# A change to a kernel

A Trainium2 kernel in raw Bass. Each change is traced through the code before it is run; then its result is given, and at the end why.

## The inputs

From the reference program:

~~~python
kernel_name = 'mk_decoder_preln_d1_seqx_r8_0a733c'
~~~

The reference program's inputs, by name, type and shape:

~~~text
x: float32 [32, 64, 512]
ctx_4096: float32 [32, 64, 512]
pos_BxS2: int32 [32, 64]
mask_BxSxS2_ik0: int32 [32, 64, 64]
L0_attn_w_q: float32 [512, 512]
L0_attn_w_k: float32 [512, 512]
L0_attn_w_v: float32 [512, 512]
L0_attn_w_o: float32 [512, 512]
L0_xattn_Wq: float32 [512, 4096]
L0_xattn_Wk: float32 [512, 1024]
L0_xattn_Wv: float32 [512, 1024]
L0_xattn_Wo: float32 [4096, 512]
L0_ffn_gate: float32 [8, 16]
L0_ffn_kernel: float32 [512, 512]
L0_ffn_bias: float32 [512]
L0_ffn_lora_A: float32 [16, 32, 512]
L0_ffn_lora_B: float32 [16, 512, 32]
L0_ffn_lora_A_shared: float32 [32, 512]
L0_ffn_lora_B_shared: float32 [512, 32]
~~~

## The kernel

This version passes the check below. Parts that the changes do not touch are left out, as marked.

~~~python
import numpy as np
import concourse.bass as bass
from concourse import mybir
F32 = mybir.dt.float32
F32R = mybir.dt.float32r
I32 = mybir.dt.int32
ALU = mybir.AluOpType
ACT = mybir.ActivationFunctionType
AX = mybir.AxisListType
P = 128
BATCH, SEQ, HIDDEN = 32, 64, 512
TOKENS = BATCH * SEQ
TILES = TOKENS // P
BLOCK = 512
NB = TOKENS // BLOCK
TPB = BLOCK // P
KC = HIDDEN // P
EPS = 1e-5
H1, D1 = 32, 16
HPG1 = P // D1
G1 = H1 // HPG1
SETS = 2
# ... lines 23 to 28 left out
LB, NLORA, RANK = 8, 16, 32
NPC = P // RANK
NCH = NLORA // NPC
def need(engine, semaphore, value):
    if not isinstance(value, int) or value > 0:
        engine.wait_ge(semaphore, value)
# ... lines 35 to 38 left out
def product3(nc, out, chunks, before=lambda c: None):
# ... lines 40 to 44 left out
        mm = nc.tensor.matmul(out, ll, rh, start=False, stop=(c == last))
# ... lines 46 to 60 left out
    def sb(self, name, shape, dt=F32):
        return self.stack.enter_context(self.nc.sbuf_tensor(self.prefix + name, shape, dt))
    def ps(self, name, shape=(P, 512)):
        return self.stack.enter_context(self.nc.psum_tensor(self.prefix + name, list(shape), F32))
# ... lines 65 to 70 left out
        self.index, self.parts = index, parts
# ... lines 72 to 77 left out
    def finish_vector(self, nc, dve, part=0):
        tiles, first = self.parts[part], self.var_base + self.before(part)
        cols = slice(tiles[0], tiles[-1] + 1)
# ... lines 81 to 88 left out
    def finish_scalar(self, nc, act, part=0):
        cols = slice(self.parts[part][0], self.parts[part][-1] + 1)
# ... lines 91 to 97 left out
        tr = nc.tensor.transpose(out[:, c * P:(c + 1) * P], src[:, c * P:(c + 1) * P], ident[:, :])
# ... lines 99 to 103 left out
class KeysAndValues:
    def __init__(self, nc, m, base, banks, x, norm1, ident, drams, wv1_hi, wv1_lo):
# ... lines 106 to 109 left out
        def sb(name, at, shape, dt=F32):
            return nc.alloc_sbuf_tensor_at("p1_" + name, shape, dt, offset=base + at)
# ... lines 112 to 124 left out
        ps_r, ps_k, ps_v = banks
# ... lines 126 to 136 left out
        part_hi, ready = {w: m.sem(f"p1_part_hi_{w}") for w in "kv"}, {w: m.sem(f"p1_ready_{w}") for w in "kv"}
        c_part, c_ready = m.sem("p1_c_part"), m.sem("p1_c_ready")
        k_done, v_done, k_terms, k_added, v_copied = (m.sem("p1_" + n) for n in ("k_done", "v_done", "k_terms", "k_added", "v_copied"))
        k_stored, v_stored = [m.sem(f"p1_k_stored{i}") for i in range(2)], [m.sem(f"p1_v_stored{i}") for i in range(2)]
        wv1_in, wv1_part, wv1_ready = (m.sem("p1_" + n) for n in ("wv1_in", "wv1_part", "wv1_ready"))
        self.k_stored, self.tables_out, self.v_done, self.c_ready = k_stored, tables_out, v_done, c_ready
# ... lines 143 to 266 left out
        def vector(dve, extra):
# ... lines 268 to 270 left out
            def value_weights_lo(n):
                h, c = n // KC, n % KC
                dve.wait_ge(part_hi["v"], n + 1)
                cols = slice(h * BLOCK, (h + 1) * BLOCK)
                nc.vector.tensor_tensor(w_lo["v"][:, c, cols], raw["v"][:, c, cols], w_hi["v"][:, c, cols], ALU.subtract).then_inc(ready["v"], 1)
            def key_weights_lo(i):
                dve.wait_ge(part_hi["k"], i + 1)
                cols = slice(i * D2, (i + 1) * D2)
                nc.vector.tensor_tensor(w_lo["k"][:, :, cols], raw["k"][:, :, cols], w_hi["k"][:, :, cols], ALU.subtract).then_inc(ready["k"], 1)
# ... lines 280 to 282 left out
            def rotate(b, i):
# ... lines 284 to 288 left out
                rotate_terms(nc, ps_k[i % 2], cos_t[:, ds(b * BLOCK, BLOCK)], sin_t[:, ds(b * BLOCK, BLOCK)], k_out[i % 2], rb[i % 2]).then_inc(k_terms, 1)
            def first():
# ... lines 291 to 315 left out
        def tensor(pe, extra):
            def keys(b, i, before=lambda c: None):
                need(pe, k_terms, b * KVH + i - 1)
                cols = slice(i * D2, (i + 1) * D2)
                product3(nc, ps_k[i % 2][:, :], [(w_hi["k"][:, c, cols], w_lo["k"][:, c, cols], c_hi[b % 2][:, c, :], c_lo[b % 2][:, c, :])
                                                 for c in range(KC)], before).then_inc(k_done, 1)
            def values(b, i):
                need(pe, v_copied, i - TPB + 1 if b == 0 and i < TPB + 2 else b * KVH + i - 1)
                t, h = i % TPB, i // TPB
                tile, cols = slice(t * P, (t + 1) * P), slice(h * BLOCK, (h + 1) * BLOCK)
                product3(nc, values_bank(b, i)[:, :], [(c_hi[b % 2][:, c, tile], c_lo[b % 2][:, c, tile], w_hi["v"][:, c, cols], w_lo["v"][:, c, cols])
                                                 for c in range(KC)]).then_inc(v_done, 1)
            def first_values():
                for c in range(KC):
                    pe.wait_ge(c_ready, c + 1)
                    pe.wait_ge(ready["v"], c + 1)
                    for i in range(TPB):
# ... lines 333 to 336 left out
                        mm = nc.tensor.matmul(out, cl, wh, start=False, stop=(c == KC - 1))
                        if c == KC - 1:
                            mm.then_inc(v_done, 1)
            def first():
# ... lines 341 to 349 left out
                pe.wait_ge(row_in, 16 * TILES)
                for n in range(2 * NB):
                    blk, part = n // 2, n % 2
                    need(pe, row_copied, n - 1)
                    for t in range(TPB):
                        tr = nc.tensor.transpose(ps_r[part][:, t * P:(t + 1) * P], rows(blk * TPB + t)[:, part * D2:(part + 1) * D2], ident[:, :])
                    tr.then_inc(row_turned, 1)
# ... lines 357 to 364 left out
            blocks(first, body)
        self.sync, self.gpsimd, self.scalar, self.vector, self.tensor = sync, gpsimd, scalar, vector, tensor
def self_attention(nc, stack_type, x, norm1, norm2, ident, wv_dram, wq_dram, wk_dram, wo_dram, heads_dram, first_drams):
    with stack_type() as stack:
        m = Memory(nc, stack, "p3_")
# ... lines 370 to 380 stand in the diff
        raw = {w: m.sb(f"raw_{w}", [P, KC, P]) for w in "qk"}
        w_hi = {w: m.sb(f"w{w}_hi", [P, KC, P], F32R) for w in "qk"}
        w_lo = {w: m.sb(f"w{w}_lo", [P, KC, P], F32R) for w in "qk"}
# ... lines 384 to 407 stand in the diff
        part_hi = {w: m.sem(f"part_hi_{w}") for w in "qko"}
        ready = {w: m.sem(f"ready_{w}") for w in "qko"}
        heads_in, zeroed = m.sem("heads_in"), m.sem("zeroed")
        done = {"q": m.sem("q_done"), "k": m.sem("k_done")}
        q_spread, k_spread = m.sem("q_spread"), m.sem("k_spread")
# ... lines 413 to 423 stand in the diff
            return it % NB
        def value_parts(it, r, j):
            g, tiles = group_of(it), slice(block_of(it) * TPB, (block_of(it) + 1) * TPB)
            src = v1[r * SEQ:(r + 1) * SEQ, tiles, g * P:(g + 1) * P].rearrange("p t (c j d) -> p t c j d", j=2, d=D1)
            dst = v_x[it % 2][j * SEQ:(j + 1) * SEQ, :, :, j * D1:(j + 1) * D1].rearrange("p (t r) c d -> p t r c d", r=2)
            return dst[:, :, r, :, :], src[:, :, :, j, :]
        @block.sync
        def _(sp):
            kv.sync(sp)
            sp.dma_start(heads[:, :], heads_dram).then_inc(heads_in, 16)
# ... lines 434 to 440 left out
        def split_hi(act, w, g, after, count):
            need(act, raw_in[w], (g + 1) * 16)
            need(act, after, count)
            dst, src = (wo_hi[:, :], wo_raw[:, :]) if w == "o" else (w_hi[w][:, :, :], raw[w][:, :, :])
            nc.scalar.activation(dst, src, ACT.Copy).then_inc(part_hi[w], 1)
        def split_lo(dve, w, g):
            need(dve, part_hi[w], g + 1)
            if w == "o":
                sub = nc.vector.tensor_tensor(wo_lo[:, :], wo_raw[:, :], wo_hi[:, :], ALU.subtract)
            else:
                sub = nc.vector.tensor_tensor(w_lo[w][:, :, :], raw[w][:, :, :], w_hi[w][:, :, :], ALU.subtract)
            sub.then_inc(ready[w], 1)
        @block.tensor
        def _(pe):
# ... lines 455 to 503 stand in the diff
                need(pe, ready["o"], group_of(it) + 1)
                need(pe, y_added, it * 2 + t // 2)
                product3(nc, ps_y[:, t % 2, :], [(o_hi[:, t * P:(t + 1) * P], o_lo[:, t * P:(t + 1) * P],
                                                  wo_hi[:, :], wo_lo[:, :])]).then_inc(y_done, 1)
            def turn_tile(t):
                need(pe, xn_ready, t + 1)
                need(pe, tile_lo, t - 1)
                for c in range(KC):
                    tr = nc.tensor.transpose(ps_t[t % 2][:, c * P:(c + 1) * P], xn[t % 2][:, c * P:(c + 1) * P], ident[:, :])
                tr.then_inc(transposed, 1)
            def values(t):
# ... lines 515 to 518 left out
                product3(nc, ps_v[t % 2][:, :], [(xt_hi[:, c, tile], xt_lo[:, c, tile], wv_hi[:, c, :], wv_lo[:, c, :])
                                                 for c in range(KC)]).then_inc(v_done, 1)
# ... lines 521 to 525 left out
            for t in range(TILES):
                if 0 < t < TILES - 1:
                    turn_tile(t + 1)
                values(t)
                if t == 8:
                    project("q", 0)
                if t == 9:
                    project("k", 0)
# ... lines 534 to 588 stand in the diff
            def tile_parts_hi(t):
                need(act, transposed, t + 1)
                need(act, kv.wv1_ready, KC)
                nc.scalar.activation(xt_hi[:, :, t * P:(t + 1) * P], ps_t[t % 2].rearrange("p (c n) -> p c n", c=KC), ACT.Copy).then_inc(tile_hi, 1)
            def copy_values(t):
                need(act, v_done, t + 1)
                nc.scalar.activation(v1[:, t, :], ps_v[t % 2][:, :], ACT.Copy).then_inc(v_copied, 1)
            def beside_values(b, i):
                if b == NB - 1 and i == 0:
                    norm1.finish_scalar(nc, act)
                if b == NB - 1 and i == KVH - 1:
                    tile_parts_hi(0)
                    tile_parts_hi(1)
            kv.scalar(act, beside_values)
            for t in range(1, TILES):
                if t > 1:
                    tile_parts_hi(t)
# ... lines 606 to 669 stand in the diff
                need(dve, y_added, it * 2 + pair)
                xs = x[:, first:first + 2, :]
                nc.vector.tensor_tensor(xs, ps_y[:, :, :], xs, ALU.add).then_inc(y_added, 1)
                if group_of(it) == G1 - 1:
                    need(dve, y_added, it * 2 + pair + 1)
                    for t in range(2):
                        norm2.collect(nc, first + t)
            def normalise_tile(t):
                need(dve, transposed, t - 1)
                norm1.apply(nc, xn[t % 2][:, :], t).then_inc(xn_ready, 1)
# ... lines 680 to 689 left out
            kv.vector(dve, beside_values)
            need(dve, kv.tables_out, 16 * 2 * NB)
            need(dve, kv.k_stored[0], 16 * NB * KVH // 2)
            for t in range(TILES):
                if 0 < t < TILES - 1:
                    normalise_tile(t + 1)
# ... lines 696 to 747 stand in the diff
                pool.wait_ge(v_placed, it + 1)
            kv.gpsimd(pool)
            need(pool, kv.v_done, NB * KVH)
            for buffer in v_x:
# ... lines 752 to 764 stand in the diff
        SCALE = 1.0 / float(np.sqrt(np.float32(D2)))
        ITS, H = KVH * NB, HPG2
        PAIR, UT = 2, TPB // 2
        UB = UT * P // SEQ
        SETS = PAIR * UB
        HALVES = 2 * ITS
        base = nc.sbuf_base
# ... lines 772 to 784 left out
        pn = [m.sb(f"pn{i}", [P, SETS, SEQ]) for i in range(2)]
        xn = [pn[i].rearrange("p j k -> p (j k)") for i in range(2)]
        pt_hi, pt_lo = (m.sb(n, [P, UT, H * SEQ], F32R) for n in ("pt_hi", "pt_lo"))
        mx, total, inv = (m.sb(n, [P, SETS]) for n in ("mx", "total", "inv"))
        o_hi, o_lo = (m.sb(n, [P, UT, H, 2, SEQ], F32R) for n in ("o_hi", "o_lo"))
        ps_s, ps_p = m.ps("ps_s"), m.ps("ps_p")
        ps_q, ps_o, ps_y = ([m.ps(f"{n}{i}") for i in range(2)] for n in ("ps_q", "ps_o", "ps_y"))
        ps_t = ps_o
# ... lines 793 to 798 left out
        s_done, s_bound, s_max, s_shifted = m.sem("s_done"), m.sem("s_bound"), m.sem("s_max"), m.sem("s_shifted")
        p_exp, p_sum, p_inv, p_norm, p_turned = (m.sem(n) for n in ("p_exp", "p_sum", "p_inv", "p_norm", "p_turned"))
        pt_part, pt_ready = m.sem("pt_part"), m.sem("pt_ready")
        pv_done, out_hi, out_lo, y_done, y_added = (m.sem(n) for n in ("pv_done", "out_hi", "out_lo", "y_done", "y_added"))
        def projections_over(engine):
            engine.wait_ge(q_done, ITS * H)
            engine.wait_ge(q_terms, ITS * H)
# ... lines 806 to 813 left out
        def _(sp):
# ... lines 815 to 827 left out
            for r in range(2):
                sp.dma_start(bound[r * SEQ:(r + 1) * SEQ, :, :].bitcast(I32), mask_dram).then_inc(mask_in, 16)
# ... lines 830 to 840 left out
        def split_q_hi(act, g, h):
            need(act, raw_in["q"][h % 2], (2 * g + h // 2 + 1) * 16)
            need(act, q_done, (g * NB - 1) * H + h + 1)
            nc.scalar.activation(w_hi["q"][h][:, :], raw["q"][h % 2][:, :], ACT.Copy).then_inc(part_hi["q"], 1)
# ... lines 845 to 847 left out
        def split_o_hi(act, g, h):
            need(act, raw_in["o"][h], (g + 1) * 16)
            need(act, y_done, g * NB * TPB)
            nc.scalar.activation(w_hi["o"][h][:, :], raw["o"][h][:, :], ACT.Copy).then_inc(part_hi["o"], 1)
# ... lines 852 to 855 left out
        def _(pe):
# ... lines 857 to 863 left out
            def scores(n):
# ... lines 865 to 876 left out
                mm.then_inc(s_done, 1)
            def turn(n):
                need(pe, p_norm, n + 1)
                need(pe, pt_ready, n)
                for t in range(UT):
                    for pair in range(PAIR):
                        i = t * PAIR + pair
                        tr = nc.tensor.transpose(ps_p[:, i * P:(i + 1) * P],
                                                 pn[n % 2][:, pair * UB + 2 * t:pair * UB + 2 * t + 2, :].rearrange("p b k -> p (b k)"), ident[:, :])
                tr.then_inc(p_turned, 1)
            def mix(n):
                it, half = n // 2, n % 2
                need(pe, v_ready, it + 1)
                need(pe, pt_ready, n + 1)
                need(pe, out_lo, n)
                for t in range(UT):
                    tile = slice((half * UT + t) * P, (half * UT + t + 1) * P)
                    for i, (v, pt) in enumerate(((v_hi, pt_hi), (v_hi, pt_lo), (v_lo, pt_hi))):
                        for r in range(2):
                            rows = slice(r * SEQ, (r + 1) * SEQ)
                            mm = nc.tensor.matmul(ps_o[r][:, t * H * SEQ:(t + 1) * H * SEQ], v[rows, tile], pt[rows, t, :],
                                                  start=(i == 0), stop=(i == 2))
                mm.then_inc(pv_done, 1)
            def output(n, t):
                if n < 0:
                    return
                need(pe, out_lo, n + 1)
                need(pe, ready["o"], 4 * (n // 2 // NB) + H)
                need(pe, y_added, n * UT + t - 1)
                for h in range(H):
                    oh, ol = (o[:, t, h, :, :].rearrange("p r q -> p (r q)") for o in (o_hi, o_lo))
                    nc.tensor.matmul(ps_y[t][:, :], oh, w_hi["o"][h][:, :], start=(h == 0), stop=False)
                    nc.tensor.matmul(ps_y[t][:, :], oh, w_lo["o"][h][:, :], start=False, stop=False)
                    mm = nc.tensor.matmul(ps_y[t][:, :], ol, w_hi["o"][h][:, :], start=False, stop=(h == H - 1))
                mm.then_inc(y_done, 1)
# ... lines 912 to 980 left out
            def exponentials(n):
                if n >= HALVES:
                    return
                need(act, s_shifted, n + 1)
                need(act, p_norm, n)
                nc.scalar.activation(p[:, :, :], s[:, :, :], ACT.Exp, scale=SCALE).then_inc(p_exp, 1)
# ... lines 987 to 990 left out
            def outputs_hi(n):
                if n < 0:
                    return
                need(act, pv_done, n + 1)
                need(act, y_done, n * UT)
                for r in range(2):
                    nc.scalar.activation(o_hi[:, :, :, r, :], ps_o[r][:, :].rearrange("p (t h q) -> p t h q", t=UT, h=H), ACT.Copy).then_inc(out_hi, 1)
# ... lines 998 to 1066 left out
            def invert(n):
                need(dve, p_exp, n + 1)
                nc.vector.tensor_reduce(total[:, :], p[:, :, :], AX.X, ALU.add).then_inc(p_sum, 1)
                need(dve, p_sum, n + 1)
                need(dve, p_norm, n)
                nc.vector.reciprocal(inv[:, :], total[:, :]).then_inc(p_inv, 1)
# ... lines 1073 to 1083 left out
            def outputs_lo(n):
                if n < 0:
                    return
                for r in range(2):
                    need(dve, out_hi, 2 * n + r + 1)
                    d = nc.vector.tensor_tensor(o_lo[:, :, :, r, :], ps_o[r][:, :].rearrange("p (t h q) -> p t h q", t=UT, h=H),
                                                o_hi[:, :, :, r, :], ALU.subtract)
                d.then_inc(out_lo, 1)
            def add(n, t):
                if n < 0:
                    return
                g, tile = output_of(n)
                need(dve, y_done, n * UT + t + 1)
                nc.vector.tensor_tensor(x[:, tile + t, :], ps_y[t][:, :], x[:, tile + t, :], ALU.add).then_inc(y_added, 1)
                if g == KVH - 1:
                    need(dve, y_added, n * UT + t + 1)
                    norm3.collect(nc, tile + t)
# ... lines 1101 to 1184 left out
            def normalise_p(n):
                need(pool, p_inv, n + 1)
                need(pool, p_turned, n - 1)
                nc.gpsimd.tensor_tensor(pn[n % 2][:, :, :], p[:, :, :], inv[:, :].unsqueeze(2).broadcast_to([P, SETS, SEQ]),
                                        ALU.mult).then_inc(p_norm, 1)
# ... lines 1190 to 1222 left out
class LoraLinear:
    BYTES = 96 * 1024
    def __init__(self, nc, m, base, banks, dead, x, norm3, ident, drams):
        self.nc, self.dead, self.x, self.norm3, self.ident = nc, dead, x, norm3, ident
# ... lines 1227 to 1231 left out
        def sb(name, shape, dt=F32):
            size = 4 * int(np.prod(shape[1:]))
            t = nc.alloc_sbuf_tensor_at("p5_" + name, shape, dt, offset=base + self.used)
            self.used += size
            return t
# ... lines 1237 to 1242 left out
        self.gate, self.eye = sb("gate", [P, NCH, LB]), sb("eye", [P, RANK])
# ... lines 1244 to 1258 left out
        self.ps_a, self.ps_t, self.ps_r, self.ps_y = banks
        self.ps_b = self.ps_a
        self.loads = {n: m.sem("lora_" + n + "_in") for n in ("pick", "la", "lb", "shared", "w")}
        self.zeroed, self.picked, self.w_part, self.w_ready = (m.sem("lora_" + n) for n in ("zeroed", "picked", "w_part", "w_ready"))
# ... lines 1263 to 1268 left out
        self.y_done, self.y_added, self.biased = (m.sem("lora_" + n) for n in ("y_done", "y_added", "biased"))
# ... lines 1270 to 1293 left out
        for part in (*self.b_hi, *self.b_lo):
# ... lines 1295 to 1338 left out
        for part in (self.a_hi, self.a_lo):
            self.nc.vector.memset(part[:, :, :].bitcast(F32), 0.0).then_inc(self.zeroed, 1)
    def picks(self, dve):
        dve.wait_ge(self.loads["pick"], 16 * (NPC + 1))
        for k in range(NCH):
            self.nc.vector.tensor_tensor(self.pick[:, k, :, :], self.gate[:, k, :].unsqueeze(2).broadcast_to([P, LB, RANK]),
                                         self.eye[:, :].unsqueeze(1).broadcast_to([P, LB, RANK]), ALU.mult).then_inc(self.picked, 1)
# ... lines 1346 to 1348 left out
    def shared_parts_lo(self, dve):
        dve.wait_ge(self.zeroed, 6)
# ... lines 1351 to 1379 left out
    def add(self, dve, n):
        for t in self.tiles(n):
            u = t % self.GT
            need(dve, self.y_done, t + 1)
            need(dve, self.biased, t + 1)
            need(dve, self.stored[u], n * 16)
            self.nc.vector.tensor_tensor(self.y[u][:, :], self.ps_y[u][:, :], self.x[:, t, :], ALU.add).then_inc(self.y_added, 1)
    def combine_a(self, pe):
        pe.wait_ge(self.picked, NCH)
        pe.wait_ge(self.loads["la"], 16)
        for c in range(KC):
            need(pe, self.a_copied, c - 1)
            for k in range(NCH):
                mm = self.nc.tensor.matmul(self.ps_a[c % 2][:, 0:LB * RANK], self.la[:, k, c * P:(c + 1) * P],
                                           self.pick[:, k, :, :].rearrange("p b r -> p (b r)"), start=(k == 0), stop=(k == NCH - 1))
            mm.then_inc(self.a_done, 1)
    def combine_b(self, pe):
        pe.wait_ge(self.loads["lb"], 16)
        for half in range(LB // NPC):
            need(pe, self.a_copied, KC - 1 + half)
            for k in range(NCH):
                mm = self.nc.tensor.matmul(self.ps_b[half][:, :], self.pick[:, k, half * NPC:(half + 1) * NPC, :].rearrange("p b r -> p (b r)"),
                                           self.lb[:, k, :], start=(k == 0), stop=(k == NCH - 1))
            mm.then_inc(self.bm_done, 1)
    def turn(self, pe, n):
        for t in self.tiles(n):
            need(pe, self.xn_ready, t + 1)
            need(pe, self.tile_lo, t - 1)
            transpose_chunks(self.nc, self.ps_t[t % self.GT], self.xn[t % self.GT], self.ident).then_inc(self.transposed, 1)
# ... lines 1409 to 1417 left out
    def linear(self, pe, n):
        q = n % 2
        need(pe, self.w_ready, 1)
        for t in self.tiles(n):
# ... lines 1422 to 1433 left out
            self.nc.tensor.matmul(self.ps_y[u][:, :], self.r_lo[:, tile], bh, start=False, stop=True).then_inc(self.y_done, 1)
def decoder_layer(nc, stack_type, x, ctx, pos, mask, wq1, wk1, wv1, wo1, wq2, wk2, wv2, wo2, gate, wf, bias, la, lb, las, lbs,
# ... lines 1436 to 1438 left out
    with stack_type() as stack:
# ... lines 1440 to 1444 left out
        xs, ident = m.sb("x_sb", [P, TILES, HIDDEN]), m.sb("ident", [P, P])
# ... lines 1446 to 1448 left out
        norm1 = Norm(buffers, semaphores, 0, (whole,), 0, 0)
        norm2 = Norm(buffers, semaphores, 1, (whole,), TILES + 1, 1)
        norm3 = Norm(buffers, semaphores, 2, (range(rest), range(rest, TILES)), 2 * (TILES + 1), 2)
        Norm.x = xs
        self_attention(nc, stack_type, xs, norm1, norm2, ident, wv1.rearrange(by_chunk, p=P), wq1.rearrange(by_chunk, p=P),
                       wk1.rearrange(by_chunk, p=P), wo1, heads_c,
                       (x.rearrange(by_tile, p=P), ident_c, pos, table_c, ctx.rearrange(by_chunk, p=P), wk2.rearrange(by_chunk, p=P),
                        wv2.rearrange(by_chunk, p=P), k_scr, v_scr, cos_scr, sin_scr))
        with stack_type() as inner:
            mi = Memory(nc, inner, "b_")
            bound = mi.sb("bound", [P, BATCH, SEQ])
            cross_attention(nc, stack_type, xs, norm2, norm3, bound, ident, mask.rearrange("(b q) k -> q b k", q=SEQ), cos_scr, sin_scr,
                            wq2.rearrange(by_chunk, p=P), wo2, k_scr, v_scr,
                            (gate, eye_c, la.rearrange("(k q) n -> q k n", q=P), lb.rearrange("(k q) n -> q k n", q=P),
                             las.rearrange(by_chunk, p=P), lbs, wf.rearrange(by_chunk, p=P), bias, out.rearrange(by_tile, p=P)))
def rotary_table():
    inv_freq = (np.float32(1.0) / np.power(np.float32(10000.0), np.arange(0, D2, 2, dtype=np.float32) / np.float32(D2))).astype(np.float32)
# ... lines 1466 to 1471 stand in the diff
    from contextlib import ExitStack
    a = {k: np.asarray(v) for k, v in inputs.items()}
    arrays = {
        "x": a["x"].reshape(TOKENS, HIDDEN),
# ... lines 1476 to 1482 stand in the diff
        "la": a["L0_ffn_lora_A"].reshape(NLORA * RANK, HIDDEN),
# ... lines 1484 to 1491 stand in the diff
    nc = bacc.Bacc("TRN2", target_bir_lowering=False, num_devices=1)
    given, args = {}, []
    for name, value in arrays.items():
        value = np.ascontiguousarray(value)
        dt = mybir.dt.uint32 if name == "pos" else mybir.dt.from_np(value.dtype)
        if name == "pos":
            value = value.view(np.uint32)
# ... lines 1499 to 1504 left out
~~~

## The check

Each version is built for the chip and then run in the instruction-level simulator with its race detector on. The run must end, and the outputs must be finite and agree with the reference within bounds. A version can fail by a data race, a semaphore race, a deadlock, NaN or inf, wrong values, a read of memory that it has not written, or a refusal by the build. The simulator fills memory that was never written with NaN and refuses most reads of bytes that still belong to an earlier tile.

## Change 1, to the kernel above

~~~diff
--- before.py
+++ after.py
@@ -370,11 +370,10 @@
         SCALE = 1.0 / float(np.sqrt(np.float32(D1)))
         ITS = G1 * NB
         BB = BLOCK // SEQ
-        UNITS, UB = 2, BB // 2
-        PARTS, PB = 4, BB // 4
-        UNITS_ALL, PARTS_ALL = ITS * UNITS, ITS * PARTS
-        ROWS, SPAN = 2, P // 2
-        COLS, PCOLS = ROWS * UB * SETS, ROWS * PB * SETS
+        ROWS, SPAN = 4, P // 4
+        HALF_ROWS, HALVES = ROWS // 2, 2
+        PARTS, PB = 4, BB // 2
+        COLS = ROWS * BB
         base = nc.sbuf_base
         xt_hi, xt_lo = m.sb("xt_hi", [P, KC, TOKENS], F32R), m.sb("xt_lo", [P, KC, TOKENS], F32R)
         v1 = m.sb("v1", [P, TILES, HIDDEN])
@@ -384,24 +383,26 @@
         wo_raw = m.sb("wo_raw", [P, HIDDEN])
         wo_hi, wo_lo = m.sb("wo_hi", [P, HIDDEN], F32R), m.sb("wo_lo", [P, HIDDEN], F32R)
         q_x = [m.sb(f"q_x{i}", [P, BB, SETS, SEQ]) for i in range(2)]
-        k_x = [m.sb(f"k_x{i}", [P, BB, SETS, SEQ]) for i in range(2)]
+        k_x = [m.sb(f"k_x{i}", [P, BLOCK]) for i in range(2)]
         v_x = [m.sb(f"v_x{i}", [P, BB, HPG1 // 2, 2 * D1]) for i in range(2)]
-        s, p = m.sb("s", [P, COLS, SEQ]), m.sb("p", [P, COLS, SEQ])
-        pn = [m.sb(f"pn{i}", [P, PCOLS, SEQ]) for i in range(2)]
-        pt = [m.sb(f"pt{i}", [P, ROWS * PB, P]) for i in range(2)]
+        s = m.sb("s", [P, ROWS, BB * SEQ])
+        pn = m.sb("pn", [P, HALVES * BB, 2, SEQ])
+        spare = m.sb("spare", [P, 1024])
         assert nc.sbuf_base == base + 154 * 1024
         wv_hi, wv_lo = (m.sb(n, [P, KC, HIDDEN], F32R) for n in ("wv_hi", "wv_lo"))
+        p = nc.alloc_sbuf_tensor_at("p3_p", [P, ROWS, BB * SEQ], F32, offset=base + 154 * 1024)
+        pt = nc.alloc_sbuf_tensor_at("p3_pt", [P, HALVES * BB, P], F32, offset=base + 162 * 1024)
         xn_at = nc.sbuf_base
         o_hi, o_lo = m.sb("o_hi", [P, BLOCK], F32R), m.sb("o_lo", [P, BLOCK], F32R)
         xn = [nc.alloc_sbuf_tensor_at(f"p3_xn{i}", [P, HIDDEN], F32, offset=xn_at + 4 * HIDDEN * i) for i in range(2)]
         assert xn_at == base + 170 * 1024 and nc.sbuf_base == xn_at + 2 * 4 * HIDDEN
         mx, total, inv = (m.sb(n, [P, COLS]) for n in ("mx", "total", "inv"))
-        heads = m.sb("heads", [P, 2 * SETS])
+        heads = m.sb("heads", [P, SETS])
         ps_qk, ps_o = m.ps("ps_qk"), m.ps("ps_o")
-        ps_p = [m.ps(f"ps_p{i}") for i in range(2)]
-        ps_s = m.ps("ps_s", (P, ROWS, UB * SETS * SEQ))
+        ps_s = m.ps("ps_s", (P, ROWS, BB * SEQ))
         ps_y = m.ps("ps_y", (P, 2, HIDDEN))
-        ps_t, ps_v = [ps_y[:, i, :] for i in range(2)], [ps_o, ps_p[0]]
+        ps_t, ps_v = [ps_y[:, i, :] for i in range(2)], [ps_o, ps_qk]
+        ps_p = [ps_qk, ps_o, ps_s[:, 0, :], ps_s[:, 1, :]]
         xn_ready, transposed, tile_hi, tile_lo = (m.sem(n) for n in ("xn_ready", "transposed", "tile_hi", "tile_lo"))
         v_done, v_copied = m.sem("v_done"), m.sem("v_copied")
         raw_in = {w: m.sem(f"raw_in_{w}") for w in "qko"}
@@ -413,11 +414,11 @@
         s_done, s_max, s_shifted = m.sem("s_done"), m.sem("s_max"), m.sem("s_shifted")
         p_exp, p_sum, p_inv, p_norm, p_turned, pt_copied = (m.sem(n) for n in ("p_exp", "p_sum", "p_inv", "p_norm", "p_turned", "pt_copied"))
         v_placed, v_moved, pv_done, out_hi, out_lo, y_done, y_added = (m.sem(n) for n in ("v_placed", "v_moved", "pv_done", "out_hi", "out_lo", "y_done", "y_added"))
-        kv = KeysAndValues(nc, m, base, ([ps_y[:, i, :] for i in range(2)], [ps_s[:, i, :] for i in range(2)], [ps_qk, ps_p[1]]), x, norm1, ident,
+        kv = KeysAndValues(nc, m, base, (ps_t, [ps_s[:, i, :] for i in range(2)], [ps_s[:, i, :] for i in range(2, 4)]), x, norm1, ident,
                            first_drams[:7] + (wv_dram,) + first_drams[7:], wv_hi, wv_lo)
         block = stack.enter_context(nc.Block())
         def projection_bank(w, it):
-            return ps_p[1] if w == "k" and it < 2 else ps_qk
+            return ps_s[:, 2 * it + "qk".index(w), :] if it < 2 else ps_qk
         def group_of(it):
             return it // NB
         def block_of(it):
@@ -455,49 +456,48 @@
             def project(w, it):
                 need(pe, ready[w], group_of(it) + 1)
                 need(pe, tile_lo, min((it + 1) * TPB, TILES))
-                if it < 2:
-                    need(pe, {"q": q_spread, "k": k_spread}[w], it)
-                elif w == "k":
+                if it > 1 and w == "k":
                     need(pe, q_spread, it)
-                else:
-                    need(pe, k_spread, it + 1)
+                    need(pe, v_copied, TILES)
+                elif it > 1:
+                    need(pe, pt_copied, (it - 2) * PARTS + 1)
                 tokens = slice(block_of(it) * BLOCK, (block_of(it) + 1) * BLOCK)
                 product3(nc, projection_bank(w, it)[:, :], [(w_hi[w][:, c, :], w_lo[w][:, c, :], xt_hi[:, c, tokens], xt_lo[:, c, tokens])
                                            for c in range(KC)]).then_inc(done[w], 1)
-            def scores(n):
-                it, first = n // UNITS, n % UNITS * UB
-                need(pe, q_spread, it + 1)
-                need(pe, k_spread, it + 1)
-                need(pe, s_shifted, n)
-                for b in range(UB):
+            def scores(it):
+                need(pe, q_spread, max(it + 1, 2))
+                need(pe, k_spread, max(it + 1, 2))
+                need(pe, s_shifted, it * HALVES)
+                need(pe, pt_copied, (it - 1) * PARTS)
+                for b in range(BB):
                     for r in range(ROWS):
                         rows = slice(r * SPAN, (r + 1) * SPAN)
-                        mm = nc.tensor.matmul(ps_s[:, r, b * SETS * SEQ:(b + 1) * SETS * SEQ],
-                                              q_x[it % 2][rows, first + b, :, :].rearrange("p e q -> p (e q)"),
-                                              k_x[it % 2][rows, first + b, :, :].rearrange("p m k -> p (m k)"), start=True, stop=True)
+                        mm = nc.tensor.matmul(ps_s[:, r, b * SEQ:(b + 1) * SEQ], q_x[it % 2][rows, b, :, :].rearrange("p e q -> p (e q)"),
+                                              k_x[it % 2][rows, b * SEQ:(b + 1) * SEQ], start=True, stop=True)
                 mm.then_inc(s_done, 1)
-            def turn(j):
-                need(pe, p_norm, j + 1)
-                need(pe, pt_copied, j - 1)
-                need(pe, k_spread, 2)
-                need(pe, v_copied, TILES)
-                for i in range(ROWS * PB):
-                    tr = nc.tensor.transpose(ps_p[j % 2][:, i * P:(i + 1) * P], pn[j % 2][:, 2 * i:2 * i + 2, :].rearrange("p m k -> p (m k)"),
-                                             ident[:, :])
-                tr.then_inc(p_turned, 1)
-            def mix(j):
-                it, u = j // PARTS, j % PARTS
-                need(pe, pt_copied, j + 1)
-                if u == 0:
-                    need(pe, v_placed, it + 1)
-                    need(pe, v_moved, it + 1)
-                    need(pe, out_lo, it)
-                for i in range(PB):
-                    b = u * PB + i
+            def turn(it):
+                for u in range(PARTS):
+                    need(pe, p_norm, it * PARTS + u + 1)
+                    if u == 0:
+                        need(pe, k_spread, min(it + 2, ITS))
+                    elif u == 1:
+                        need(pe, out_lo, it)
+                    else:
+                        need(pe, s_shifted, min((it + 1) * HALVES + 1, ITS * HALVES))
+                    for i in range(PB):
+                        tr = nc.tensor.transpose(ps_p[u][:, i * P:(i + 1) * P], pn[:, u * PB + i, :, :].rearrange("p j k -> p (j k)"),
+                                                 ident[:, :])
+                    tr.then_inc(p_turned, 1)
+            def mix(it):
+                need(pe, pt_copied, (it + 1) * PARTS)
+                need(pe, v_placed, it + 1)
+                need(pe, v_moved, it + 1)
+                need(pe, out_lo, it)
+                for b in range(BB):
                     for c in range(HPG1 // 2):
-                        r, e = c // SETS, c % SETS
+                        h, e = c // SETS, c % SETS
                         mm = nc.tensor.matmul(ps_o[c * 2 * D1:(c + 1) * 2 * D1, b * SEQ:(b + 1) * SEQ], v_x[it % 2][:, b, c, :],
-                                              pt[j % 2][:, r * PB + i, e * SEQ:(e + 1) * SEQ], start=True, stop=True)
+                                              pt[:, h * BB + b, e * SEQ:(e + 1) * SEQ], start=True, stop=True)
                 mm.then_inc(pv_done, 1)
             def output(it, t):
                 need(pe, out_lo, it + 1)
@@ -534,55 +534,59 @@
                 if t == 10:
                     project("q", 1)
                 if t == 11:
+                    project("k", 1)
+                if t == 12:
                     scores(0)
-                if t == 12:
-                    project("k", 1)
-                if t == 13:
-                    scores(1)
-            for n in range(UNITS_ALL):
-                it, w = n // UNITS, n % UNITS
-                if n > 0:
-                    mix(2 * n - 2)
-                    mix(2 * n - 1)
-                turn(2 * n)
-                turn(2 * n + 1)
-                if n + 2 < UNITS_ALL:
-                    scores(n + 2)
-                if it + 2 < ITS:
-                    project("kq"[w], it + 2)
-                if it > 0:
-                    output(it - 1, 2 * w)
-                    output(it - 1, 2 * w + 1)
-            mix(PARTS_ALL - 2)
-            mix(PARTS_ALL - 1)
-            for t in range(TPB):
-                output(ITS - 1, t)
+            for it in range(1, ITS + 2):
+                if it < ITS:
+                    scores(it)
+                if it + 1 < ITS:
+                    project("k", it + 1)
+                if it > 1:
+                    output(it - 2, 0)
+                    output(it - 2, 1)
+                if it <= ITS:
+                    turn(it - 1)
+                if it + 1 < ITS:
+                    project("q", it + 1)
+                if it > 1:
+                    output(it - 2, 2)
+                    output(it - 2, 3)
+                if it <= ITS:
+                    mix(it - 1)
         @block.scalar
         def _(act):
             def spread_q(it):
                 need(act, done["q"], it + 1)
-                need(act, s_done, (it - 1) * UNITS)
+                need(act, s_done, it - 1)
                 for e in range(SETS):
                     c = nc.scalar.activation(q_x[it % 2][:, :, e, :], projection_bank("q", it)[:, :].rearrange("p (b q) -> p b q", q=SEQ), ACT.Copy,
                                              scale=heads[:, e:e + 1])
                 c.then_inc(q_spread, 1)
-            def spread_k(it):
+            def copy_k(it):
                 need(act, done["k"], it + 1)
-                need(act, s_done, (it - 1) * UNITS)
-                for j in range(SETS):
-                    c = nc.scalar.activation(k_x[it % 2][:, :, j, :], projection_bank("k", it)[:, :].rearrange("p (b q) -> p b q", q=SEQ), ACT.Copy,
-                                             scale=heads[:, SETS + j:SETS + j + 1])
-                c.then_inc(k_spread, 1)
-            def exponentials(n):
-                need(act, s_shifted, n + 1)
-                need(act, p_norm, n * 2)
-                nc.scalar.activation(p[:, :, :], s[:, :, :], ACT.Exp, scale=SCALE).then_inc(p_exp, 1)
-            def copy_turned(j):
-                need(act, p_turned, j + 1)
-                need(act, pv_done, j - 1)
-                nc.scalar.activation(pt[j % 2].rearrange("p i q -> p (i q)"), ps_p[j % 2][:, :], ACT.Copy).then_inc(pt_copied, 1)
+                need(act, s_done, it - 1)
+                nc.scalar.activation(k_x[it % 2][:, :], projection_bank("k", it)[:, :], ACT.Copy).then_inc(k_spread, 1)
+            def exponentials(it, h):
+                need(act, s_shifted, it * HALVES + h + 1)
+                need(act, p_norm, (it - 1) * PARTS + (h + 1) * HALVES)
+                need(act, v_done, TILES)
+                rows = slice(h * HALF_ROWS, (h + 1) * HALF_ROWS)
+                nc.scalar.activation(p[:, rows, :], s[:, rows, :], ACT.Exp, scale=SCALE).then_inc(p_exp, 1)
+            def copy_turned(it, u):
+                need(act, p_turned, it * PARTS + u + 1)
+                need(act, pv_done, it)
+                nc.scalar.activation(pt[:, u * PB:(u + 1) * PB, :].rearrange("p i q -> p (i q)"), ps_p[u][:, :], ACT.Copy).then_inc(pt_copied, 1)
+            def move_values(it):
+                need(act, pv_done, it - 1)
+                need(act, zeroed, 2)
+                need(act, v_copied, min((it + 1) * TPB, TILES))
+                for r in range(2):
+                    dst, src = value_parts(it, r, 1 - r)
+                    c = nc.scalar.activation(dst, src, ACT.Copy)
+                c.then_inc(v_moved, 1)
             def outputs_hi(it):
-                need(act, pv_done, (it + 1) * PARTS)
+                need(act, pv_done, it + 1)
                 need(act, transposed, TILES)
                 need(act, y_done, it * TPB)
                 nc.scalar.activation(o_hi[:, :], ps_o[:, :], ACT.Copy).then_inc(out_hi, 1)
@@ -606,64 +610,66 @@
                 copy_values(t - 1)
                 if 3 <= t < 6:
                     split_hi(act, "qko"[t - 3], 0, done["q"], 0)
-                if t == 9:
+                if t == 7:
+                    move_values(0)
+                if t == 10:
                     act.wait_ge(heads_in, 16)
                     spread_q(0)
+                    copy_k(0)
                 if t == 11:
-                    spread_k(0)
+                    spread_q(1)
                 if t == 12:
-                    spread_q(1)
-                if t == 14:
-                    exponentials(0)
-                    spread_k(1)
+                    copy_k(1)
             copy_values(TILES - 1)
-            exponentials(1)
-            for n in range(UNITS_ALL):
-                it, w = n // UNITS, n % UNITS
+            exponentials(0, 0)
+            exponentials(0, 1)
+            for it in range(1, ITS + 2):
                 g, b = group_of(it), block_of(it)
-                if w == 0 and it > 0:
-                    outputs_hi(it - 1)
-                copy_turned(2 * n)
-                copy_turned(2 * n + 1)
-                if w == 0 and b == 1 and g > 0:
-                    split_hi(act, "o", g, y_done, (it - 1) * TPB)
-                if n + 2 < UNITS_ALL:
-                    exponentials(n + 2)
-                if it + 2 < ITS:
-                    if w == 0:
-                        spread_k(it + 2)
-                    else:
-                        spread_q(it + 2)
-                if w == 1 and b == NB - 3 and g + 1 < G1:
-                    split_hi(act, "k", g + 1, done["k"], it + 3)
-                if w == 0 and b == NB - 2 and g + 1 < G1:
+                if it > 1:
+                    outputs_hi(it - 2)
+                if b == 2 and 0 < g < G1:
+                    split_hi(act, "o", g, y_done, (it - 2) * TPB)
+                if it < ITS:
+                    move_values(it)
+                if it + 1 < ITS:
+                    copy_k(it + 1)
+                if it < ITS:
+                    exponentials(it, 0)
+                if it <= ITS:
+                    for u in range(3):
+                        copy_turned(it - 1, u)
+                if it < ITS:
+                    exponentials(it, 1)
+                if it <= ITS:
+                    copy_turned(it - 1, 3)
+                if b == NB - 2 and g + 1 < G1:
+                    split_hi(act, "k", g + 1, done["k"], it + 2)
+                if it + 1 < ITS:
+                    spread_q(it + 1)
+                if b == NB - 2 and g + 1 < G1:
                     split_hi(act, "q", g + 1, done["q"], it + 2)
-            outputs_hi(ITS - 1)
         @block.vector
         def _(dve):
-            def shift(n):
-                sc = ps_s.rearrange("p r (j k) -> p (r j) k", k=SEQ)
-                need(dve, s_done, n + 1)
-                nc.vector.tensor_reduce(mx[:, :], sc, AX.X, ALU.max).then_inc(s_max, 1)
+            def half(tensor, h):
+                return tensor[:, h * HALF_ROWS:(h + 1) * HALF_ROWS, :].rearrange("p r (b k) -> p (r b) k", k=SEQ)
+            def shift(it, h):
+                n, cols = it * HALVES + h, slice(h * COLS // HALVES, (h + 1) * COLS // HALVES)
+                need(dve, s_done, it + 1)
+                nc.vector.tensor_reduce(mx[:, cols], half(ps_s, h), AX.X, ALU.max).then_inc(s_max, 1)
                 need(dve, s_max, n + 1)
-                need(dve, p_exp, n)
-                nc.vector.tensor_tensor(s[:, :, :], sc, mx[:, :].unsqueeze(2).broadcast_to([P, COLS, SEQ]),
+                need(dve, p_exp, n - 1)
+                nc.vector.tensor_tensor(half(s, h), half(ps_s, h), mx[:, cols].unsqueeze(2).broadcast_to([P, COLS // HALVES, SEQ]),
                                         ALU.subtract).then_inc(s_shifted, 1)
-            def invert(n):
+            def invert(it, h):
+                n, cols = it * HALVES + h, slice(h * COLS // HALVES, (h + 1) * COLS // HALVES)
                 need(dve, p_exp, n + 1)
-                nc.vector.tensor_reduce(total[:, :], p[:, :, :], AX.X, ALU.add).then_inc(p_sum, 1)
+                nc.vector.tensor_reduce(total[:, cols], half(p, h), AX.X, ALU.add).then_inc(p_sum, 1)
                 need(dve, p_sum, n + 1)
-                need(dve, p_norm, n * 2)
-                nc.vector.reciprocal(inv[:, :], total[:, :]).then_inc(p_inv, 1)
+                need(dve, p_norm, (it - 1) * PARTS + (h + 1) * HALVES)
+                nc.vector.reciprocal(inv[:, cols], total[:, cols]).then_inc(p_inv, 1)
             def outputs_lo(it):
                 need(dve, out_hi, it + 1)
                 nc.vector.tensor_tensor(o_lo[:, :], ps_o[:, :], o_hi[:, :], ALU.subtract).then_inc(out_lo, 1)
-            def move_values(it):
-                need(dve, pv_done, (it - 1) * PARTS)
-                need(dve, v_copied, min((it + 1) * TPB, TILES))
-                for r in range(2):
-                    c = nc.vector.tensor_copy(*value_parts(it, r, 1 - r))
-                c.then_inc(v_moved, 1)
             def add(it, pair):
                 first = block_of(it) * TPB + 2 * pair
                 need(dve, y_done, it * TPB + 2 * pair + 2)
@@ -696,52 +702,44 @@
                 tile_parts_lo(t)
                 if 3 <= t < 6:
                     split_lo(dve, "qko"[t - 3], 0)
-                if t == 6:
-                    dve.wait_ge(zeroed, 2)
-                    move_values(0)
-                if t == 13:
-                    shift(0)
-            shift(1)
-            invert(0)
-            for n in range(UNITS_ALL):
-                it, w = n // UNITS, n % UNITS
+                if t >= TILES - 2:
+                    shift(0, t - TILES + 2)
+            invert(0, 0)
+            invert(0, 1)
+            for it in range(1, ITS + 2):
                 g, b = group_of(it), block_of(it)
-                if w == 0 and it > 1:
-                    add(it - 2, 1)
-                if w == 1 and it > 0:
-                    add(it - 1, 0)
-                if w == 0 and it > 0:
-                    outputs_lo(it - 1)
-                if n + 1 < UNITS_ALL:
-                    invert(n + 1)
-                if w == 0 and b == 1 and g > 0:
+                if it > 2:
+                    add(it - 3, 1)
+                if it > 1:
+                    outputs_lo(it - 2)
+                if b == 2 and 0 < g < G1:
                     split_lo(dve, "o", g)
-                if n + 2 < UNITS_ALL:
-                    shift(n + 2)
-                if w == 1 and it + 1 < ITS:
-                    move_values(it + 1)
-                if w == 1 and b == NB - 3 and g + 1 < G1:
+                if b == NB - 1 and g + 1 < G1:
+                    split_lo(dve, "q", g + 1)
+                if it < ITS:
+                    shift(it, 0)
+                    shift(it, 1)
+                if it > 1:
+                    add(it - 2, 0)
+                if it < ITS:
+                    invert(it, 0)
+                    invert(it, 1)
+                if b == NB - 2 and g + 1 < G1:
                     split_lo(dve, "k", g + 1)
-                if w == 0 and b == NB - 2 and g + 1 < G1:
-                    split_lo(dve, "q", g + 1)
-            add(ITS - 2, 1)
-            outputs_lo(ITS - 1)
-            add(ITS - 1, 0)
             add(ITS - 1, 1)
         @block.gpsimd
         def _(pool):
-            def normalise_p(j):
-                n, h = j // 2, j % 2
-                need(pool, p_inv, n + 1)
-                need(pool, p_turned, j - 1)
-                part = p.rearrange("p (r j) k -> p r j k", r=ROWS)[:, :, h * PB * SETS:(h + 1) * PB * SETS, :]
-                scale = inv.rearrange("p (r j) -> p r j", r=ROWS)[:, :, h * PB * SETS:(h + 1) * PB * SETS]
-                nc.gpsimd.tensor_tensor(pn[j % 2].rearrange("p (r j) k -> p r j k", r=ROWS), part,
-                                        scale.unsqueeze(3).broadcast_to([P, ROWS, PB * SETS, SEQ]), ALU.mult).then_inc(p_norm, 1)
+            def normalise_p(it, u):
+                h, first = u // 2, u % 2 * PB
+                need(pool, p_inv, it * HALVES + h + 1)
+                need(pool, p_turned, (it - 1) * PARTS + u + 1)
+                part = p.rearrange("p r (b k) -> p r b k", k=SEQ)[:, h * HALF_ROWS:(h + 1) * HALF_ROWS, first:first + PB, :]
+                scale = inv.rearrange("p (r b) -> p r b", r=ROWS)[:, h * HALF_ROWS:(h + 1) * HALF_ROWS, first:first + PB]
+                nc.gpsimd.tensor_tensor(pn[:, u * PB:(u + 1) * PB, :, :].rearrange("p b j k -> p j b k"), part,
+                                        scale.unsqueeze(3).broadcast_to([P, HALF_ROWS, PB, SEQ]), ALU.mult).then_inc(p_norm, 1)
             def place_values(it):
-                need(pool, pv_done, (it - 1) * PARTS)
+                need(pool, pv_done, it - 1)
                 need(pool, v_copied, min((it + 1) * TPB, TILES))
-                need(pool, p_norm, it * PARTS)
                 for r in range(2):
                     c = nc.gpsimd.tensor_copy(*value_parts(it, r, r))
                 c.then_inc(v_placed, 1)
@@ -752,13 +750,11 @@
                 nc.gpsimd.memset(buffer[:, :, :, :], 0.0).then_inc(zeroed, 1)
             pool.wait_ge(zeroed, 2)
             place_values(0)
-            normalise_p(0)
-            normalise_p(1)
-            for n in range(1, UNITS_ALL):
-                normalise_p(2 * n)
-                normalise_p(2 * n + 1)
-                if n % UNITS == 1 and n // UNITS + 1 < ITS:
-                    place_values(n // UNITS + 1)
+            for it in range(ITS):
+                for u in range(PARTS):
+                    normalise_p(it, u)
+                if it + 1 < ITS:
+                    place_values(it + 1)
 def cross_attention(nc, stack_type, x, norm2, norm3, bound, ident, mask_dram, cos_scr, sin_scr, wq_dram, wo_dram, k_scr, v_scr, linear_drams):
     with stack_type() as stack:
         m = Memory(nc, stack, "p4_")
@@ -1466,6 +1462,8 @@
     angle = np.arange(MAX_POS, dtype=np.float32)[:, None] * inv_freq[None, :]
     cos, sin = np.cos(angle).astype(np.float32), np.sin(angle).astype(np.float32)
     return np.concatenate([cos, cos, sin, -sin], axis=1)
+def by_row_groups(w):
+    return w.reshape(HIDDEN, G1, 2, SETS, 2, D1).transpose(0, 1, 2, 4, 3, 5).reshape(HIDDEN, HIDDEN)
 def kernel(**inputs):
     import concourse.bacc as bacc
     from concourse.bass_utils import run_bass_kernel_spmd
@@ -1476,7 +1474,7 @@
         "ctx": a["ctx_4096"].reshape(TOKENS, HIDDEN).T,
         "pos": a["pos_BxS2"].reshape(TILES, P).T,
         "mask": a["mask_BxSxS2_ik0"].reshape(TOKENS, SEQ),
-        "wq1": a["L0_attn_w_q"].T, "wk1": a["L0_attn_w_k"].T, "wv1": a["L0_attn_w_v"].T, "wo1": a["L0_attn_w_o"].T,
+        "wq1": by_row_groups(a["L0_attn_w_q"].T), "wk1": by_row_groups(a["L0_attn_w_k"].T), "wv1": a["L0_attn_w_v"].T, "wo1": a["L0_attn_w_o"].T,
         "wq2": a["L0_xattn_Wq"], "wk2": a["L0_xattn_Wk"], "wv2": a["L0_xattn_Wv"], "wo2": a["L0_xattn_Wo"],
         "gate": a["L0_ffn_gate"].T.reshape(NCH, NPC, LB).transpose(1, 0, 2),
         "wf": a["L0_ffn_kernel"], "bias": a["L0_ffn_bias"].reshape(1, HIDDEN),
@@ -1484,8 +1482,7 @@
         "lb": a["L0_ffn_lora_B"].transpose(0, 2, 1).reshape(NLORA * RANK, HIDDEN),
         "las": a["L0_ffn_lora_A_shared"].T, "lbs": a["L0_ffn_lora_B_shared"].T,
         "ident_c": np.eye(P, dtype=np.float32),
-        "heads_c": np.repeat(np.tile(np.concatenate([np.repeat(np.eye(SETS, dtype=np.float32), SETS, axis=0),
-                                                     np.tile(np.eye(SETS, dtype=np.float32), (SETS, 1))], axis=1), (2, 1)), D1, axis=0),
+        "heads_c": np.repeat(np.tile(np.eye(SETS, dtype=np.float32), (HPG1 // SETS, 1)), D1, axis=0),
         "eye_c": np.tile(np.eye(RANK, dtype=np.float32), (NPC, 1)),
         "table_c": rotary_table(),
     }
~~~

### Trace

1. Hunks in order:
   - Sizes: ROWS=4, SPAN=32, PARTS=4, PB=4, HALVES=2, COLS=32, ITS=16.
   - SBUF: `k_x` unmasked; `s`, `pn` resized; a new `spare`; `p` and `pt` placed over `wv_hi`/`wv_lo`; `heads` is [P,2].
   - PSUM: `ps_qk`, `ps_o`, `ps_s` (4 banks), `ps_y` (2 banks). `ps_p = [ps_qk, ps_o, ps_s[0], ps_s[1]]`, `ps_v = [ps_o, ps_qk]`.
   - `kv` takes its banks from `ps_t` and `ps_s`; first projections go to `ps_s`, later ones to `ps_qk`.
   - PE: `project`, `scores`, `turn`, `mix` and their loop.
   - ScalarE: `copy_k`, half-wise exponentials, `copy_turned`, `move_values`.
   - VectorE: half-wise `shift` and `invert`, loop reordered. Pool: `normalise_p` per part.
   - Host: `by_row_groups` on wq1/wk1, and a new `heads_c`.

2. Space. In KiB: xt 64, v1 32, raw/w_hi/w_lo 12, wo 6, q_x 8, k_x 4, v_x 8, s 8, pn 8, spare 4. The sum is 154, so the assert holds. `p` covers 154–162 and `pt` 162–170, exactly under `wv_hi`/`wv_lo`, and `xn_at` is 170 as asserted. PSUM totals 1+1+4+2 = 8 banks.

3. Does writing `p` hit live `wv_hi`? `need(act, v_done, TILES)` in `exponentials` makes all 16 value products finish first, and `pt` is written only downstream of that. Those bytes are dead by then. The internal offsets of `kv` are left out, so the moved `v_x` cannot be compared with them.

4. Head layout. Columns of a group were (h,e,j,d) and become (h,j,e,d). Row group r = 2h+j then holds e=0,1 in 16-row pieces, and `heads[:, e]` is one where (p//16)%2 == e, so masked q times plain k picks one head. `pn[:, h*8+b, j, k]` takes `p[:, 2h+j, b, k]`; u*PB = 8h+first agrees. The transpose gives (j,k) by (e,q). `mix` uses c = 2h+e with value head 2c+j, which is the original order, so unpermuted v and wo match. The values are right.

5. Row tiles in `scores`. Row group r writes only `ps_s[:, r, ...]`, its own bank, at K=32 and start partitions 0/32/64/96. The Trainium skill's PSUM page forbids different row tiles in one bank at once; four separate banks satisfy it.

6. First projections. q0, k0, q1, k1 land in banks 0, 1, 2, 3 of `ps_s`. Could `scores(0)` overwrite one before it is copied? It waits `max(it + 1, 2)` = 2 on both `q_spread` and `k_spread`, so all four copies are done. No deadlock: PE t=12 needs `copy_k(1)` at ScalarE t=12, whose `tile_parts_hi(12)` needs `turn_tile(12)`, issued at PE t=11.

7. `ps_qk`, first trip. PE loop it=1 issues `scores(1)`, then `project("k", 2)`, then `turn(0)`. The projection waits `q_spread >= 2` and `v_copied >= 16`, then writes `ps_qk` and raises done["k"] to 3. Its reader is ScalarE's `copy_k(2)`, which waits done["k"] >= 3 and raises `k_spread` from 2 to 3. Next, `turn(0)` at u=0 writes `ps_p[0]`, the same bank, after `need(pe, p_norm, 1)` and `need(pe, k_spread, min(it + 2, ITS))`, that is 2. Is 2 enough? It is reached after `copy_k(0)` and `copy_k(1)`, at t=12 of the tile loop. It says nothing about `copy_k(2)`.

8. Another path that could order it: p_norm >= 1 comes from `normalise_p(0,0)`, from `invert(0,0)`, from `exponentials(0,0)`, which ScalarE issues before its it loop and so before `copy_k(2)`. `scores(1)` waited s_shifted >= 2, from shifts of it=0, and pt_copied >= 0. The u=0 transposes have no other wait. PE program order only puts them after the projection's writes, not after ScalarE's read. Nothing closes the gap.

9. Middle trip, it=2: `scores(2)`, `project("k",3)`, `output(0,0)`, `output(0,1)`, `turn(1)`. The turn needs k_spread >= 3, but `copy_k(3)` makes it 4. The outputs wait out_lo >= 1, from `outputs_hi(0)`, which ScalarE issues before `copy_k(3)`; p_norm >= 5 comes from `exponentials(1,0)` of it=1. Still unordered. Last trips: `turn(13)` waits 15 while `copy_k(15)` makes 16, unordered; `turn(14)` waits 16, with no projection left, which is sound. So `turn(j)` follows k projection j+2, whose copy needs count j+3; the printed count is one short on trips j=0 to 13.

10. The other bank waits. `project("k", it)` needs q_spread >= it, so q of it-1 has left `ps_qk`. `project("q", it)` needs pt_copied (it-2)*4+1, the u=0 copy of `turn(it-2)`: sound. u=1 into `ps_o` waits out_lo >= it: sound. u=2,3 into `ps_s` 0,1 wait for the first half-shift of the next scores, which frees both. `scores(it)` waits pt_copied (it-1)*4, so the turned parts are copied out.

11. Deadlock in the steady loop. At it=1 ScalarE `exponentials(1,0)` needs p_norm 2 (Pool, no turn needed) and s_shifted 3, from `shift(1,0)` after `scores(1)` and p_exp 1. `copy_turned(0,0..2)` precedes `exponentials(1,1)`; turn u=2 needs only s_shifted 3. Weight splits: k at it=2 waits done["k"] 4, reached at PE it=2, before `project("k",4)` at it=3. For it=6, o waits y_done 16, reached at PE it=5. No cycle appears.

12. `move_values` on ScalarE waits zeroed, pv_done it-1 and v_copied; its buffers alternate by it%2, and `mix` waits v_moved. Half buffers `s`, `p`, `inv` are held by p_exp n-1 and p_norm thresholds of the matching half. These are ordered.

13. Forecast: the build should go through and the loop should not stall. The first fault should be the missing order between `copy_k(2)` reading `ps_qk` and the transposes of `turn(0)` writing it. The skill treats such a pair in one bank and quadrant as a collision. Wrong scores would follow from it, but the unordered pair exists on every schedule and is met first, as a data race.

Verdict before the run: it fails with a data race (chance of passing: 4 in 100).

### Result

The version failed with a data race.

~~~text
PsumBankConflict: PSUM bank conflict (core 0): PE WRITE(p3_ps_qk) and the earlier Activation READ(p3_ps_qk) both use PSUM bank 0, partitions 0-31, and nothing orders them: the earlier instruction is Activation instruction #125 and engine PE is only synchronized with Activation instructions through #121.
Prior Instruction I-4221 : ACT Activation wait:S[p3_s_done]>=1 out=[dt.float32@p3_k_x0_set:[[512, 128], [1, 512]]] in=[dt.float32@p3_ps_qk_set:[[512, 128], [1, 512]], 0, 1, 0] func=ActivationFunctionType.Copy  update:S[p3_k_spread]++1
Current Instruction I-1663 :  PE Matmult wait:S[p3_k_spread]>=2 out=[dt.float32@p3_ps_qk_set:[[512, 128], [1, 128]]] in=[dt.float32@ident_set:[[128, 128], [1, 128]], dt.float32@p3_pn_set:[[2048, 128], [1, 128]]] start_tensor_calc=True stop_tensor_calc=True is_transpose=True tile_size=(128, 128) tile_position=(0, 0) 
~~~

## Trying a fix

Steps 7 to 9 found this fault. Activation #125, reading `p3_ps_qk` into `p3_k_x0` under `p3_s_done`>=1, is `copy_k(2)`; PE's transpose waits `p3_k_spread`>=2 and knows Activation only through #121. The wait must count copy j+2, hence `it + 3`, capped at `ITS`.

~~~diff
--- before.py
+++ after.py
@@ -480,5 +480,5 @@
                     need(pe, p_norm, it * PARTS + u + 1)
                     if u == 0:
-                        need(pe, k_spread, min(it + 2, ITS))
+                        need(pe, k_spread, min(it + 3, ITS))
                     elif u == 1:
                         need(pe, out_lo, it)
~~~

With count 3, `turn(0)` follows `copy_k(2)`, and each later turn follows the copy of the projection issued just before it. `copy_k(it + 1)` stands before the exponentials and turned copies of its ScalarE trip and needs no turn of the same PE trip, so no cycle appears. The cap holds the last trips at 16. The remaining risk is a hidden conflict, likeliest where moved buffers meet the left-out layout of `kv`. Chance of passing: 88 in 100.

The patched version failed with a data race.

~~~text
RaceCondition: Serialization hazard (Pool instruction with Q7 core 4 reading SBUF partitions 64-79 then Pool instruction with Q7 core 0 reading SBUF partitions 64-79): the earlier instruction is Pool instruction #62 and engine Pool is only synchronized with Pool instructions through #58 when the current instruction issues; two Q7 cores both reading, or both writing, the same 16 SBUF partitions at the same time can corrupt data and hang the Pool engine (seen on trn2 hardware). Make the Pool engine wait for the earlier instruction's completion before it issues the current one.
Earlier instruction:
I-5813 :  PL TensorTensor wait:S[p3_p_inv]>=2 out=[dt.float32@p3_pn_set+1536:[[2048, 128], [64, 2], [128, 4], [1, 64]]] in=[dt.float32@p3_p_49_set+1280:[[2048, 128], [512, 2], [1, 256]], dt.float32@p3_inv_set+20:[[32, 128], [8, 2], [1, 4], [0, 64]]] op=AluOpType.mult  update:S[p3_p_norm]++1
[cut]
~~~

### A second try, on top of the first

The `p3_ps_qk` conflict is gone; a fault it hid now shows. Pool #62, with `p3_p_inv`>=2 and `pn` offset 1536, is `normalise_p(0, 3)`: it starts at partition 0, so core 4 reads 64-79. The instruction's partner is cut; it is likely the r=1 copy of `place_values(1)`, starting at partition 64, so its core 0 reads 64-79. Pool knows only #58, likely the last copy of `place_values(0)`, which `pool.wait_ge(v_placed, it + 1)` covers. The change deleted `need(pool, p_norm, it * PARTS)`, the only wait for the normalisations; `pv_done` at `it - 1` is too early. A repair must await all `it * PARTS` of them before the r=1 copy. Restoring the line covers every trip; the opposite direction is already held by `v_placed`.

~~~diff
--- before.py
+++ after.py
@@ -740,4 +740,5 @@
             def place_values(it):
                 need(pool, pv_done, it - 1)
+                need(pool, p_norm, it * PARTS)
                 need(pool, v_copied, min((it + 1) * TPB, TILES))
                 for r in range(2):
~~~

Before `place_values(it)` Pool has issued exactly `it * PARTS` normalisations, so the count is reachable and covers #62 and its counterparts on later trips. The wait is for Pool's own earlier work, whose inputs do not need this placement, so it adds no cycle. The first copy of each placement uses the same cores as before. A fault further on, in the moved buffers or a later bank use, remains possible but less likely. Chance of passing: 90 in 100.

The patched version passed the check.

The runs confirm both waits: with the first alone, the `ps_qk` conflict gave way to the Pool hazard; with both, the check passed. The patched version was not run on a chip. Both faults are cured and the change is kept. Given up is overlap of `turn` with `copy_k`, and of the r=0 copy, which needs no such wait, with `normalise_p`. "each later turn" is too wide: trips of `turn(14)` and `turn(15)` issue no projection. The second instruction of the Pool pair was inferred, since the message is cut before it; the `v_placed` cover is in the printed code.

## Why change 1 failed

Two rules decide. By the Trainium skill's PSUM page, two engines on one bank and quadrant must be ordered; a collision gives status 1004 and wrong reads, and the code also lets the transpose overwrite k before it is copied. The old kernel kept turned tiles in separate `ps_p` banks, and of the q and k projections put only the first two k ones in `ps_p[1]`, guarded by `k_spread` >= 2.

The second rule is for Pool. Its cores are counted from the operand's start partition, so a full-height `normalise_p` and an r=1 copy of `place_values` give partitions 64-79 to different cores. The Trainium skill's GPSIMD page says that consecutive Pool instructions are no barrier between cores; the message adds that two cores reading the same 16 partitions can corrupt data and hang the engine on trn2. The old `need(pool, p_norm, it * PARTS)` kept them apart. Chip behaviour: not run.

The trace in hindsight. Step 7 decided the first fault, naming `copy_k(2)` and `turn(0)`; steps 8 and 9 excluded other orderings and counted the affected trips correctly. Step 11 is false in "turn u=2 needs only s_shifted 3": `turn(0)` at u=2 also waits `p_norm` >= 3, met by `normalise_p(0, 2)` after `invert(0, 1)`, so its conclusion stands. The trace missed the second fault: step 1 lists only `normalise_p` for Pool, and no step notices that the change dropped the `p_norm` wait from `place_values`. The patched version's pass settles, for the simulator, the values of step 4, the absence of a stall in step 11, and the overlay doubt that step 3 left open because the `kv` offsets are left out.

To carry over. When a change lets transposes share a PSUM bank with a prefetched projection, number the latest projection issued before them and check that some wait orders the transposes after the copy of that projection, not only after the one before.
